# Pool-side fill of an extra SBUF tile between the row gathers of the hop and softmax passes

A Trainium2 kernel in raw Bass, reviewed for correctness before it was run.

## The reference

~~~python
import numpy as np
import jax
import jax.numpy as jnp
def _softmax(x, axis=-1):
    return jax.nn.softmax(x, axis=axis)
def _gelu(x):
    return jax.nn.gelu(x, approximate=True)
def _silu(x):
    return jax.nn.silu(x)
def _sigmoid(x):
    return jax.nn.sigmoid(x)
def _layernorm(x, axis=-1, eps=1e-05):
    m = jnp.mean(x, axis=axis, keepdims=True)
    v = jnp.var(x, axis=axis, keepdims=True)
    return (x - m) / jnp.sqrt(v + eps)
def _scatter_add(tgt, idx, src, axis=0):
    return tgt.at[idx].add(src)
def _segment_sum(src, seg, n):
    return jax.ops.segment_sum(src, seg, n)
kernel_name = 'mk_gnn_resnorm_d4_gnn_r8_0f7d98'
def setup_inputs(seed: int=0):
    np.random.seed(seed)
    _w = jnp.asarray
    def _rec_inputs():
        import jax
        import jax.numpy as jnp
        _gk = jax.random.key(seed)
        x = -0.0003713 + 1 * jax.random.normal(jax.random.fold_in(_gk, 1), (6250, 128), jnp.float32)
        src = jax.random.randint(jax.random.fold_in(_gk, 2), (100000,), 0, 6250, jnp.int32)
        dst = jax.random.randint(jax.random.fold_in(_gk, 3), (100000,), 0, 6250, jnp.int32)
        _o = jnp.argsort(dst, stable=True)
        src = src[_o]
        dst = dst[_o]
        edge_type_8 = jax.random.randint(jax.random.fold_in(_gk, 13), (100000,), 0, 8, jnp.int32)
        edge_weight = jax.random.uniform(jax.random.fold_in(_gk, 14), (100000,), jnp.float32, 0.0, 1)
        node_type_8 = jax.random.randint(jax.random.fold_in(_gk, 15), (6250,), 0, 8, jnp.int32)
        return (x, src, dst, edge_type_8, edge_weight, node_type_8)
    x, src, dst, edge_type_8, edge_weight, node_type_8 = _rec_inputs()
    def _L0_gnn_setup():
        import jax, jax.numpy as jnp
        import numpy as np
        N_NODES = 12500
        N_EDGES = 400000
        FIN = 128
        FOUT = 128
        K = 4
        key = jax.random.key(seed)
        k1, k2, k3, k4 = jax.random.split(key, 4)
        x = jax.random.normal(k1, (N_NODES, FIN), dtype=jnp.float32)
        edge_index = jax.random.randint(k2, (2, N_EDGES), 0, N_NODES, dtype=jnp.int64)
        edge_weight = jax.random.uniform(k3, (N_EDGES,), dtype=jnp.float32)
        weights = jax.random.normal(k4, (K, FIN, FOUT), dtype=jnp.float32)
        return {'x': x, 'edge_index': edge_index, 'edge_weight': edge_weight, 'weights': weights}
    _L0_gnn_all = _L0_gnn_setup()
    _L0_gnn_in = {k: v for k, v in _L0_gnn_all.items() if k in ('weights',)}
    del _L0_gnn_all
    def _L1_gnn_setup():
        import jax, jax.numpy as jnp
        import numpy as np
        N = 6250
        E = 100000
        DIN = 128
        DH = 128
        H = 8
        DK = DH // H
        TN = 8
        TE = 8
        NB = 4
        def _decomp(x, nt, w_comp, w_basis):
            T = w_comp.shape[0]
            W = (w_comp @ w_basis).reshape(T, x.shape[-1], -1)
            h_all = jnp.einsum('ni,tio->tno', x, W)
            return h_all[nt, jnp.arange(x.shape[0])]
        key = jax.random.key(seed)
        ks = jax.random.split(key, 20)
        inp = {}
        inp['node_feat'] = jax.random.normal(ks[0], (N, DIN), jnp.float32)
        inp['node_type'] = jax.random.randint(ks[1], (N,), 0, TN)
        inp['src'] = jax.random.randint(ks[2], (E,), 0, N)
        inp['dst'] = jax.random.randint(ks[3], (E,), 0, N)
        inp['edge_type'] = jax.random.randint(ks[4], (E,), 0, TE)
        s = 0.05
        for i, nm in enumerate(['k', 'q', 'v', 'a']):
            inp['w_comp_' + nm] = jax.random.normal(ks[5 + 2 * i], (TN, NB), jnp.float32) * s
            inp['w_basis_' + nm] = jax.random.normal(ks[6 + 2 * i], (NB, DIN * DH), jnp.float32) * s
        inp['relation_pri'] = jnp.ones((TE, H), jnp.float32)
        inp['relation_att'] = jax.random.uniform(ks[13], (TE, H, DK, DK), jnp.float32, -0.25, 0.25)
        inp['relation_msg'] = jax.random.uniform(ks[14], (TE, H, DK, DK), jnp.float32, -0.25, 0.25)
        inp['loop_weight'] = jax.random.uniform(ks[15], (DIN, DH), jnp.float32, -0.08, 0.08)
        inp['bias'] = jnp.zeros((DH,), jnp.float32)
        return inp
    _L1_gnn_all = _L1_gnn_setup()
    _L1_gnn_in = {k: v for k, v in _L1_gnn_all.items() if k in ('w_comp_k', 'w_basis_k', 'w_comp_q', 'w_basis_q', 'w_comp_v', 'w_basis_v', 'w_comp_a', 'w_basis_a', 'relation_pri', 'relation_att', 'relation_msg', 'loop_weight', 'bias')}
    del _L1_gnn_all
    def _L2_gnn_setup():
        import jax, jax.numpy as jnp
        import numpy as np
        N, E, F, H, C = (6250, 100000, 128, 4, 32)
        NEG_SLOPE = 0.2
        key = jax.random.key(seed)
        k0, k1, k2, k3, k4 = jax.random.split(key, 5)
        x = jax.random.normal(k0, (N, F), dtype=jnp.float32)
        edge_index = jax.random.randint(k1, (2, E), 0, N, dtype=jnp.int64)
        s_w = 1.0 / np.sqrt(F).astype(np.float32)
        W_l = jax.random.normal(k2, (H * C, F), dtype=jnp.float32) * s_w
        W_r = jax.random.normal(k3, (H * C, F), dtype=jnp.float32) * s_w
        att = jax.random.normal(k4, (H, C), dtype=jnp.float32) * (1.0 / np.sqrt(C).astype(np.float32))
        bias = jnp.zeros((H * C,), dtype=jnp.float32)
        return {'x': x, 'edge_index': edge_index, 'W_l': W_l, 'W_r': W_r, 'att': att, 'bias': bias}
    _L2_gnn_all = _L2_gnn_setup()
    _L2_gnn_in = {k: v for k, v in _L2_gnn_all.items() if k in ('W_l', 'W_r', 'att', 'bias')}
    del _L2_gnn_all
    def _L3_gnn_setup():
        import jax, jax.numpy as jnp
        import numpy as np
        N = 6250
        E = 75000
        FEAT = 128
        H = 8
        D = FEAT // H
        key = jax.random.key(seed)
        ks = jax.random.split(key, 8)
        s = 1.0 / np.sqrt(FEAT)
        inp = {'node_features': jax.random.normal(ks[0], (N, FEAT), dtype=jnp.float32), 'edge_index': jax.random.randint(ks[1], (2, E), 0, N, dtype=jnp.int64), 'Wq': jax.random.normal(ks[2], (FEAT, FEAT), dtype=jnp.float32) * s, 'bq': jnp.zeros((FEAT,), dtype=jnp.float32), 'Wk': jax.random.normal(ks[3], (FEAT, FEAT), dtype=jnp.float32) * s, 'bk': jnp.zeros((FEAT,), dtype=jnp.float32), 'Wv': jax.random.normal(ks[4], (FEAT, FEAT), dtype=jnp.float32) * s, 'bv': jnp.zeros((FEAT,), dtype=jnp.float32), 'Wo': jax.random.normal(ks[5], (FEAT, FEAT), dtype=jnp.float32) * s, 'bo': jnp.zeros((FEAT,), dtype=jnp.float32)}
        return inp
    _L3_gnn_all = _L3_gnn_setup()
    _L3_gnn_in = {k: v for k, v in _L3_gnn_all.items() if k in ('Wq', 'bq', 'Wk', 'bk', 'Wv', 'bv', 'Wo', 'bo')}
    del _L3_gnn_all
    return {'x': x, 'src': src, 'dst': dst, 'edge_type_8': edge_type_8, 'edge_weight': edge_weight, 'node_type_8': node_type_8, 'L0_gnn_weights': _L0_gnn_in['weights'], 'L1_gnn_w_comp_k': _L1_gnn_in['w_comp_k'], 'L1_gnn_w_basis_k': _L1_gnn_in['w_basis_k'], 'L1_gnn_w_comp_q': _L1_gnn_in['w_comp_q'], 'L1_gnn_w_basis_q': _L1_gnn_in['w_basis_q'], 'L1_gnn_w_comp_v': _L1_gnn_in['w_comp_v'], 'L1_gnn_w_basis_v': _L1_gnn_in['w_basis_v'], 'L1_gnn_w_comp_a': _L1_gnn_in['w_comp_a'], 'L1_gnn_w_basis_a': _L1_gnn_in['w_basis_a'], 'L1_gnn_relation_pri': _L1_gnn_in['relation_pri'], 'L1_gnn_relation_att': _L1_gnn_in['relation_att'], 'L1_gnn_relation_msg': _L1_gnn_in['relation_msg'], 'L1_gnn_loop_weight': _L1_gnn_in['loop_weight'], 'L1_gnn_bias': _L1_gnn_in['bias'], 'L2_gnn_W_l': _L2_gnn_in['W_l'], 'L2_gnn_W_r': _L2_gnn_in['W_r'], 'L2_gnn_att': _L2_gnn_in['att'], 'L2_gnn_bias': _L2_gnn_in['bias'], 'L3_gnn_Wq': _L3_gnn_in['Wq'], 'L3_gnn_bq': _L3_gnn_in['bq'], 'L3_gnn_Wk': _L3_gnn_in['Wk'], 'L3_gnn_bk': _L3_gnn_in['bk'], 'L3_gnn_Wv': _L3_gnn_in['Wv'], 'L3_gnn_bv': _L3_gnn_in['bv'], 'L3_gnn_Wo': _L3_gnn_in['Wo'], 'L3_gnn_bo': _L3_gnn_in['bo']}
def reference(x, src, dst, edge_type_8, edge_weight, node_type_8, L0_gnn_weights, L1_gnn_w_comp_k, L1_gnn_w_basis_k, L1_gnn_w_comp_q, L1_gnn_w_basis_q, L1_gnn_w_comp_v, L1_gnn_w_basis_v, L1_gnn_w_comp_a, L1_gnn_w_basis_a, L1_gnn_relation_pri, L1_gnn_relation_att, L1_gnn_relation_msg, L1_gnn_loop_weight, L1_gnn_bias, L2_gnn_W_l, L2_gnn_W_r, L2_gnn_att, L2_gnn_bias, L3_gnn_Wq, L3_gnn_bq, L3_gnn_Wk, L3_gnn_bk, L3_gnn_Wv, L3_gnn_bv, L3_gnn_Wo, L3_gnn_bo):
    import jax
    import jax.numpy as jnp
    def _L0_gnn_ref(x, edge_index, edge_weight, weights):
        import jax, jax.numpy as jnp
        import numpy as np
        N_NODES = 12500
        N_EDGES = 400000
        FIN = 128
        FOUT = 128
        K = 4
        N, d = x.shape
        Kh = weights.shape[0]
        row, col = (edge_index[0], edge_index[1])
        def spmm(z):
            return jax.ops.segment_sum(edge_weight[:, None] * z[col], row, num_segments=N)
        z = x
        y = z @ weights[0]
        for k in range(1, Kh):
            z = spmm(z)
            y = y + z @ weights[k]
        return y / jnp.sqrt(jnp.asarray(d, dtype=x.dtype))
    def _L1_gnn_ref(node_feat, node_type, src, dst, edge_type, w_comp_k, w_basis_k, w_comp_q, w_basis_q, w_comp_v, w_basis_v, w_comp_a, w_basis_a, relation_pri, relation_att, relation_msg, loop_weight, bias):
        import jax, jax.numpy as jnp
        import numpy as np
        N = 6250
        E = 100000
        DIN = 128
        DH = 128
        H = 8
        DK = DH // H
        TN = 8
        TE = 8
        NB = 4
        def _decomp(x, nt, w_comp, w_basis):
            T = w_comp.shape[0]
            W = (w_comp @ w_basis).reshape(T, x.shape[-1], -1)
            h_all = jnp.einsum('ni,tio->tno', x, W)
            return h_all[nt, jnp.arange(x.shape[0])]
        n = node_feat.shape[0]
        scale = (DH / H) ** (-0.5)
        k = _decomp(node_feat, node_type, w_comp_k, w_basis_k).reshape(n, H, DK)
        q = _decomp(node_feat, node_type, w_comp_q, w_basis_q).reshape(n, H, DK)
        v = _decomp(node_feat, node_type, w_comp_v, w_basis_v).reshape(n, H, DK)
        kt = jnp.einsum('nhi,thij->tnhj', k, relation_att)[edge_type, src]
        e = (q[dst] * kt).sum(-1) * relation_pri[edge_type] * scale
        m = jax.ops.segment_max(e, dst, num_segments=n)
        ex = jnp.exp(e - m[dst])
        denom = jax.ops.segment_sum(ex, dst, num_segments=n)
        a = ex / denom[dst]
        vt = jnp.einsum('nhi,thij->tnhj', v, relation_msg)[edge_type, src]
        agg = jax.ops.segment_sum(a[..., None] * vt, dst, num_segments=n)
        agg = agg.reshape(n, DH)
        out = _decomp(agg, node_type, w_comp_a, w_basis_a)
        out = out + node_feat @ loop_weight + bias
        return jax.nn.relu(out)
    def _L2_gnn_ref(x, edge_index, W_l, W_r, att, bias):
        import jax, jax.numpy as jnp
        import numpy as np
        N, E, F, H, C = (6250, 100000, 128, 4, 32)
        NEG_SLOPE = 0.2
        n = x.shape[0]
        x_l = (x @ W_l.T).reshape(n, H, C)
        x_r = (x @ W_r.T).reshape(n, H, C)
        loop = jnp.arange(n, dtype=edge_index.dtype)
        src = jnp.concatenate([edge_index[0], loop])
        dst = jnp.concatenate([edge_index[1], loop])
        e = jax.nn.leaky_relu(x_l[src] + x_r[dst], NEG_SLOPE)
        logits = jnp.einsum('ehc,hc->eh', e, att)
        m = jax.ops.segment_max(logits, dst, num_segments=n)
        m = jnp.where(jnp.isfinite(m), m, 0.0)
        num = jnp.exp(logits - m[dst])
        den = jax.ops.segment_sum(num, dst, num_segments=n)
        alpha = num / jnp.maximum(den[dst], 1e-16)
        out = jax.ops.segment_sum(alpha[:, :, None] * x_l[src], dst, num_segments=n)
        return out.reshape(n, H * C) + bias
    def _L3_gnn_ref(node_features, edge_index, Wq, bq, Wk, bk, Wv, bv, Wo, bo):
        import jax, jax.numpy as jnp
        import numpy as np
        N = 6250
        E = 75000
        FEAT = 128
        H = 8
        D = FEAT // H
        n = node_features.shape[0]
        src, dest = (edge_index[0], edge_index[1])
        q = (node_features @ Wq.T + bq).reshape(n, H, D)
        k = (node_features @ Wk.T + bk).reshape(n, H, D)
        v = (node_features @ Wv.T + bv).reshape(n, H, D)
        scores = jnp.einsum('ehd,ehd->eh', q[src], k[dest]) / np.sqrt(D)
        seg_max = jax.ops.segment_max(scores, src, num_segments=n)
        ex = jnp.exp(scores - seg_max[src])
        seg_sum = jax.ops.segment_sum(ex, src, num_segments=n)
        weights = ex / seg_sum[src]
        weighted_values = v[src] * weights[..., None]
        agg = jax.ops.segment_sum(weighted_values, dest, num_segments=n)
        out = agg.reshape(n, FEAT) @ Wo.T + bo
        return out
    edge_index = jnp.stack([src, dst])
    x = _layernorm(x + _L0_gnn_ref(x, edge_index, edge_weight, L0_gnn_weights), axis=-1)
    x = _layernorm(x + _L1_gnn_ref(x, node_type_8, src, dst, edge_type_8, L1_gnn_w_comp_k, L1_gnn_w_basis_k, L1_gnn_w_comp_q, L1_gnn_w_basis_q, L1_gnn_w_comp_v, L1_gnn_w_basis_v, L1_gnn_w_comp_a, L1_gnn_w_basis_a, L1_gnn_relation_pri, L1_gnn_relation_att, L1_gnn_relation_msg, L1_gnn_loop_weight, L1_gnn_bias), axis=-1)
    x = _layernorm(x + _L2_gnn_ref(x, edge_index, L2_gnn_W_l, L2_gnn_W_r, L2_gnn_att, L2_gnn_bias), axis=-1)
    x = _layernorm(x + _L3_gnn_ref(x, edge_index, L3_gnn_Wq, L3_gnn_bq, L3_gnn_Wk, L3_gnn_bk, L3_gnn_Wv, L3_gnn_bv, L3_gnn_Wo, L3_gnn_bo), axis=-1)
    return x
_drawn_inputs = setup_inputs
def setup_inputs(seed=0):
    import zlib
    import numpy as np
    out = dict(_drawn_inputs(seed))
    spreads = {'L1_gnn_relation_pri': (1.0, 0.6),
     'L1_gnn_bias': (0.0, 0.8),
     'L2_gnn_bias': (0.0, 0.1),
     'L3_gnn_bq': (0.0, 0.1),
     'L3_gnn_bk': (0.0, 2.0),
     'L3_gnn_bv': (0.0, 0.1),
     'L3_gnn_bo': (0.0, 0.1)}
    factors = {'L1_gnn_w_comp_k': 8.0,
     'L1_gnn_w_basis_k': 8.0,
     'L1_gnn_w_comp_q': 8.0,
     'L1_gnn_w_basis_q': 8.0,
     'L1_gnn_w_comp_v': 8.0,
     'L1_gnn_w_basis_v': 8.0,
     'L1_gnn_w_comp_a': 8.0,
     'L1_gnn_w_basis_a': 8.0,
     'L1_gnn_relation_att': 8.0,
     'L1_gnn_relation_msg': 8.0,
     'L1_gnn_loop_weight': 2.847}
    for name, (base, spread) in spreads.items():
        noise = np.random.default_rng([zlib.crc32(name.encode()), seed]).standard_normal(out[name].shape)
        drawn = base * np.exp(spread * noise) if base else spread * noise
        out[name] = jnp.asarray(drawn.astype(out[name].dtype))
    for name, factor in factors.items():
        out[name] = (out[name] * factor).astype(out[name].dtype)
    return out
~~~

## The kernel before

This version passed the check below.

Parts that the change does not touch are left out, as marked.

~~~python
from contextlib import ExitStack
import concourse.bass as bass
from concourse import mybir
ALU = mybir.AluOpType
ACT = mybir.ActivationFunctionType
AX = mybir.AxisListType
F32 = mybir.dt.float32
BF16 = mybir.dt.bfloat16
I32 = mybir.dt.int32
P = 128
N = 6250
E = 100000
D = 128
NBLK = -(-N // P)
NP = NBLK * P
TAIL = N - (NBLK - 1) * P
TYPES = 8
BASES = 4
G = 4
SLOTS = 4
EARLY = 16
EC = -(-E // (P * G * SLOTS)) * G * SLOTS
PADS = EC * P - E
EMAIN = E // P
HIS = NBLK + 1
CH = -(-((E + NBLK * P - 1) // P) // (G * SLOTS)) * G * SLOTS
NSLOT = CH * P
BEHIND = -(-PADS // P) * P
WINDOW = G
DEEP = 8
LEAD = 1
GROUPS = CH // G
ROUNDS = GROUPS // SLOTS
MOST_WCH = 32
PAD_ROWS = 4096
PAD_STEP, PAD_SKIP = 7, 3
CU = EC
GU = CU // G
TU = 98
QU = CU // TU
RING = 16
SPAN = TU + NBLK
assert PAD_STEP * (CH - 1) + PAD_SKIP * (P - 1) < N
AFTER = NSLOT - E
assert TU * QU == CU and RING * G == 64 and NBLK < (RING - 2) * G
NBD = NBLK + NBLK % 2
NPD = NBD * P
TQ = 104
QT = CH // TQ
SPARE = SLOTS * G
BIG = 1.0e30
EPS = 1e-5
TINY = 1e-16
# ... lines 54 to 62 left out
def tools(nc, k, ctx, phase):
    def sb(name, shape, dt=F32):
        return ctx.enter_context(nc.sbuf_tensor(f"{phase}_{name}", shape, dt))
    def ps(name, shape, dt=F32):
        return ctx.enter_context(nc.psum_tensor(f"{phase}_{name}", shape, dt))
    def sem(name):
        semaphore = nc.alloc_semaphore(f"{phase}_{name}")
# ... lines 70 to 74 left out
def meet(nc, k, shared, name):
    arrived = nc.alloc_semaphore(f"{name}_arrived")
# ... lines 77 to 756 left out
    sb, ps, sem = tools(nc, k, stack, name)
    half = CH // 2
    lst = sb("lst", [TU, QU, P * 4])
    chosen = sb("chosen", [TU, QU, SPAN])
    zero = sb("zero", [TU, half], BF16)
    before = sb("before", [TU, QU, 4])
    starts = sb("starts", [TU, QU, P])
    changed = sb("changed", [1, CH])
    breaks_sb = sb("breaks_sb", [TQ, QT, P], BF16)
    end = sb("end", [1, P], BF16)
    picked = ps("picked", [P, 2, 512])
    turned = ps("turned", [TQ, 2, 512], BF16)
    led = sem("led")
    loaded = sem("loaded")
    chosen_ok = sem("chosen_ok")
    found = sem("found")
    picked_ok = sem("picked_ok")
    taken = sem("taken")
    turned_ok = sem("turned_ok")
    flagged = sem("flagged")
    stored = sem("stored")
    by_edge = lst[:].rearrange("p q (e f) -> p q e f", f=4)
    rows_before = table[LEAD - 1:LEAD - 1 + CU * P, :].rearrange("(q p e) f -> p q e f", q=QU, e=P)[:, :, 0, :]
    @shared.sync
    def _(sp):
        sp.dma_start(lst[:], table[LEAD:LEAD + CU * P, :].rearrange("(q p e) f -> p q (e f)", q=QU, e=P)).then_inc(loaded, 16)
        sp.dma_start(before[:], rows_before).then_inc(led, 16)
        sp.wait_ge(flagged, 3)
        sp.dma_start(breaks[0:NSLOT].rearrange("(q p e) -> p q e", q=QT, e=P), breaks_sb[:]).then_inc(stored, 16)
        sp.dma_start(breaks[NSLOT:NSLOT + P].rearrange("(a b) -> a b", a=1), end[:]).then_inc(stored, 16)
        sp.wait_ge(stored, 32)
    @shared.tensor
    def _(pe):
        pe.wait_ge(chosen_ok, 1)
        pe.wait_ge(found, 2)
        pick_columns(nc, picked, zero, lambda q: starts[:, q, :], chosen).then_inc(picked_ok, 1)
        pe.wait_ge(taken, 2)
        for q in range(QT):
            last = nc.tensor.transpose(turned[:, q // 4, q % 4 * P:(q % 4 + 1) * P], o.begins[:, q * TQ:(q + 1) * TQ], k.identb[:])
        last.then_inc(turned_ok, 1)
    @shared.vector
    def _(dve):
        nc.vector.memset(end[:], -BIG).then_inc(flagged, 1)
        nc.vector.memset(changed[:, 0:1], 1.0)
        nc.vector.tensor_tensor(changed[:, 1:CH], o.block_base[0:1, 1:CH], o.block_base[0:1, 0:CH - 1], ALU.not_equal)
        nc.vector.memset(zero[:], 0.0)
        for q in range(QU):
            hi = min(CH, TU * q + SPAN)
            last = nc.vector.tensor_scalar(chosen[:, q, 0:hi - TU * q], o.chunk[0:TU, TU * q:hi], o.chunk_no[0:TU, q:q + 1],
                                           None, ALU.is_equal)
        last.then_inc(chosen_ok, 1)
        dve.wait_ge(loaded, 16)
        nc.vector.tensor_tensor(starts[:, :, 1:P], by_edge[:, :, 1:P, 0], by_edge[:, :, 0:P - 1, 0],
                                ALU.not_equal).then_inc(found, 1)
        dve.wait_ge(led, 16)
        nc.vector.tensor_tensor(starts[:, :, 0:1], by_edge[:, :, 0:1, 0], before[:, :, 0:1], ALU.not_equal).then_inc(found, 1)
        dve.wait_ge(picked_ok, 1)
        nc.vector.tensor_copy(o.begins[:].rearrange("p (h c) -> p h c", h=2), picked[:, :, 0:half]).then_inc(taken, 1)
        dve.wait_ge(taken, 1)
        nc.vector.tensor_tensor(o.begins[0:1, :], o.begins[0:1, :], changed[:], ALU.max).then_inc(taken, 1)
        dve.wait_ge(turned_ok, 1)
        for h in range(2):
            nc.vector.tensor_scalar(breaks_sb[:, 4 * h:4 * h + 4, :], turned[:, h, :].rearrange("p (q e) -> p q e", q=4), -BIG,
                                    None, ALU.mult).then_inc(flagged, 1)
        nc.vector.memset(o.begins[0:1, 0:CH:o.stretch], 1.0)
def hop(nc, k, o, table_in, table_out, name, tally=None, rank=None, shared=None, listed=None, early=None):
    with ExitStack() as ctx:
        sb, ps, sem = tools(nc, k, ctx, name)
        total = sb("total", [P, NBLK, D])
        odd = k.x[:, 0:NBLK, :]
        rows = sb("rows", [P, RING * G, D])
        weighted = sb("weighted", [P, SLOTS, G, P])
        sums = ps("sums", [P, 2, G, D])
        got = [sem(f"got{s}") for s in range(RING)]
        landed = sem("landed")
        hot = sem("hot")
        summed = sem("summed")
        added = sem("added")
        joined = sem("joined")
        stored = sem("stored")
        running = sem("running")
        placed = sem("placed")
        if early is not None:
            sent = sem("sent")
        pieces = [slice(n * NBLK // 7, (n + 1) * NBLK // 7) for n in range(7)]
        if tally is not None:
            tally_hi = sb("tally_hi", [P, 2, G, HIS], BF16)
            tally_lo = sb("tally_lo", [P, 2, G, P], BF16)
            zero = sb("zero", [P, P], BF16)
            tallies = ps("tallies", [HIS, P])
            zeroed = sem("zeroed")
            marked = sem("marked")
            tallied = sem("tallied")
        ranking = 0
        if rank is not None:
            keys, rec, first_place, next_place, places, at_column, groups = rank
            ranking = groups // (DEEP // 2)
            assert ranking * (DEEP // 2) == groups
            oh_hi = sb("oh_hi", [P, SLOTS, G, HIS], BF16)
            oh_lo = sb("oh_lo", [P, SLOTS, G, P], BF16)
            oh_lo_t = sb("oh_lo_t", [P, 2, G, P])
            next_sb = sb("next_sb", [P, 2, HIS])
            picked = sb("picked", [P, G, HIS])
            same = sb("same", [P, G, P])
            base = sb("base", [P, 2, G])
            earlier = sb("earlier", [P, 2, G])
            column = sb("column", [P, 2, G])
            next_ps = ps("next_ps", [P, 512])
            turned = ps("turned", [P, 2, G, P], BF16)
            nexts = ps("nexts", [P, 2, G, P])
            keyrow = ps("keyrow", [P, G, P])
            taken = sem("taken")
            onehots = sem("onehots")
            turned_ok = sem("turned_ok")
            lo_t = sem("lo_t")
            rows_ok = sem("rows_ok")
            next_ready = sem("next_ready")
            next_copied = sem("next_copied")
            looked = sem("looked")
            matched = sem("matched")
            ranked = sem("ranked")
        rounds = GROUPS // DEEP
        block = open_block(nc, ctx, shared)
        def all_rounds(engine, body, between=None):
            body(0, True, ranking > 0)
            if ranking > 1:
                with engine.Fori(1, ranking) as i:
                    body(i, False, True)
            if between is not None:
                between()
            with engine.Fori(max(ranking, 1), rounds) as i:
                body(i, False, False)
        if rank is not None:
            @block.scalar
            def _(act):
                def turn_onehots(r, b):
                    act.wait_ge(turned_ok, r + 1)
                    act.wait_ge(looked, r * G + G)
                    nc.scalar.copy(oh_lo_t[:, b, :, :], turned[:, b, 0:G, :]).then_inc(lo_t, 1)
                def a_group(r, b):
                    act.wait_ge(matched, r + 1)
                    nc.scalar.copy(column[:, b, :], rec[:, bass.ds(at_column + r * G, G), 0:1]
                                   .rearrange("p g a -> p (g a)")).then_inc(taken, 1)
                    for g in range(G):
                        if g == G - 1:
                            turn_onehots(r + 1, 1 - b)
                        act.wait_ge(next_ready, r * G + g + 1)
                        act.wait_ge(looked, r * G + g + 2 * G - 1)
                        nc.scalar.copy(next_sb[:, g % 2, :], next_ps[:, 0:HIS]).then_inc(next_copied, 1)
                turn_onehots(0, 0)
                with act.Fori(0, groups // 2) as i:
                    for b in range(2):
                        a_group(i * 2 + b, b)
                act.wait_ge(next_ready, groups * G + 1)
                nc.scalar.copy(next_place[:], next_ps[:, 0:HIS])
        @block.gpsimd
        def _(pool):
            if listed is not None:
                pool.wait_ge(listed, 2)
            for n in range(GU):
                s = n % RING
                if n >= RING:
                    pool.wait_ge(summed, n - RING + 2 + NBLK // G + SLOTS)
                    pool.sem_inc(running, 1)
                for g in range(G):
                    c = n * G + g
                    nc.gpsimd.indirect_dma_start(rows[:, s * G + g, :], None, table_in,
                                                 bass.IndirectOffsetOnAxis(ap=o.gather[:, c:c + 1], axis=0),
                                                 ).then_inc(got[s], 16)
            if early is not None:
                sorted_table, count = early
                pool.wait_ge(placed, 1)
                for c in range(count):
                    nc.gpsimd.indirect_dma_start(sorted_table, bass.IndirectOffsetOnAxis(ap=places[:, c:c + 1], axis=0),
                                                 rec[:, c, :], None).then_inc(sent, 16)
                pool.wait_ge(sent, 16 * count)
        @block.tensor
        def _(pe):
            def rank_columns(r, s, half):
                b = s % 2
                if half == 0:
                    pe.wait_ge(lo_t, r + 1)
                    pe.wait_ge(ranked, r + 1)
                for g in range(2 * half, 2 * half + 2):
                    pe.wait_ge(next_copied, r * G + g + 1)
                    nc.tensor.matmul(next_ps[:, 0:HIS], oh_lo[:, s, g, :], oh_hi[:, s, g, :], start=False,
                                     stop=False, skip_group_check=True).then_inc(next_ready, 1)
                    nc.tensor.matmul(nexts[:, b, g, 0:HIS], oh_lo_t[:, b, g, :], next_sb[:, g % 2, :], start=True,
                                     stop=True).then_inc(looked, 1)
                    if g == 0:
                        pe.wait_ge(taken, r + 1)
                        pe.wait_ge(onehots, r + 2)
                        pe.wait_ge(matched, r + 2)
                        for h in range(G):
                            last = nc.tensor.transpose(keyrow[:, h, :], column[:, b, h:h + 1].to_broadcast([P, P]),
                                                       k.ident[:])
                        last.then_inc(rows_ok, 1)
                        for h in range(G):
                            last = nc.tensor.transpose(turned[:, 1 - b, h, :], oh_lo[:, (s + 1) % SLOTS, h, :], k.identb[:])
                        last.then_inc(turned_ok, 1)
            def a_round(i, first, ranks):
                for s in range(DEEP):
                    b = s % 2
                    n = i * DEEP + s
                    slots = load_blocks(nc, pe.engine, o.slot[:, bass.ds(n * G, G)], G, RING * G - 1)
                    need = pe.value_load(o.need[:, bass.ds(n, 1)], min_val=1, max_val=GU)
                    pe.wait_ge(landed, need)
                    pe.wait_ge(hot, n + 1)
                    pe.wait_ge(added, (n + 1) * G)
                    for g in range(G):
                        last = nc.tensor.matmul(sums[:, b, g, :], weighted[:, s % SLOTS, g, :],
                                                rows[:, bass.ds(slots[g], 1), :], start=True, stop=True)
                    last.then_inc(summed, 1)
                    if tally is not None:
                        pe.wait_ge(marked, n + 1)
                        for g in range(G):
                            last = nc.tensor.matmul(tallies[:], tally_hi[:, b, g, :], tally_lo[:, b, g, :], start=False,
                                                    stop=False, skip_group_check=True)
                        last.then_inc(tallied, 1)
                    if ranks:
                        rank_columns(i * (DEEP // 2) + s // 2, s // 2, s % 2)
            pe.sem_inc(summed, SLOTS)
            if tally is not None:
                pe.sem_inc(tallied, 2)
                pe.wait_ge(zeroed, 1)
                nc.tensor.matmul(tallies[:], zero[:, 0:HIS], zero[:], start=True, stop=False, skip_group_check=True)
            if rank is not None:
                pe.sem_inc(looked, 2 * G)
                rows_first = (k.ident[:], first_place[:])
                turned_first = (first_place[:], k.ident[0:HIS, 0:HIS])
                nc.tensor.matmul(next_ps[:, 0:HIS], *(rows_first if first_place.shape[0] == P else turned_first), start=True,
                                 stop=False, skip_group_check=True).then_inc(next_ready, 1)
                pe.wait_ge(onehots, 1)
                for h in range(G):
                    last = nc.tensor.transpose(turned[:, 0, h, :], oh_lo[:, 0, h, :], k.identb[:])
                last.then_inc(turned_ok, 1)
            all_rounds(pe, a_round)
        @block.vector
        def _(dve):
            def weigh(n, s):
                for g in range(G):
                    c = bass.ds(n * G + g, 1)
# ... lines 999 to 1061 left out
                        if s % 2 == 1:
                            rank_same(r, s // 2)
                        elif not (first and s == 0):
                            rank_pick(r - 1, (s // 2 - 1) % SLOTS)
            def last_pick():
                rank_pick(groups - 1, (groups - 1) % SLOTS).then_inc(placed, 1)
            all_rounds(dve, a_round, last_pick if rank is not None else None)
            for n in (GROUPS - 2, GROUPS - 1):
                add(n, n % 2)
            dve.wait_ge(added, GROUPS * G + 2 * G)
            for here in pieces:
                nc.vector.tensor_tensor(total[:, here, :], total[:, here, :], odd[:, here, :], ALU.add).then_inc(joined, 1)
            if tally is not None:
                dve.wait_ge(tallied, GROUPS + 2)
                nc.vector.tensor_copy(tally[1][:], tallies[:])
        @block.sync
        def _(sp):
            home = table_out.rearrange("(b p) f -> p b f", p=P)
            for n in range(GU):
                sp.wait_ge(got[n % RING], (n // RING + 1) * 16 * G)
                sp.sem_inc(landed, 1)
            for n, here in enumerate(pieces):
                sp.wait_ge(joined, n + 1)
                sp.dma_start(home[:, here, :], total[:, here, :]).then_inc(stored, 16)
            sp.wait_ge(stored, 16 * len(pieces))
    return placed
def scatter_ranked(nc, k, shared, rec, places, table, name, placed, begin, nodes_in, types_in, mixed_hops, normed,
                   weighed, mixed_bases):
    sent = [nc.alloc_semaphore(f"{name}_sent{s}") for s in range(SLOTS)]
    k.semaphores.extend(sent)
    @shared.gpsimd
    def _(pool):
        def behind_dense(c):
            if c == 48:
                pool.wait_ge(nodes_in, 4)
            if c == 96:
                pool.wait_ge(types_in, 4)
            if c >= 104 and (c - 104) % 7 == 0 and (c - 104) // 7 < BATCHES:
                pool.wait_ge(mixed_hops, 2 + (c - 104) // 7 + 1)
            if c == 188:
                pool.wait_ge(normed, 4)
            if c == 208:
                pool.wait_ge(weighed, 4)
            if c >= 216 and (c - 216) % 16 == 0 and (c - 216) // 16 * 3 + 3 <= NBD:
                pool.wait_ge(mixed_bases, (c - 216) // 16 * 3 + 3)
        pool.wait_ge(placed, 1)
        for c in range(begin, EC):
            behind_dense(c - begin)
            nc.gpsimd.indirect_dma_start(table, bass.IndirectOffsetOnAxis(ap=places[:, c:c + 1], axis=0),
                                         rec[:, c, :], None).then_inc(sent[c % SLOTS], 16)
        for s in range(SLOTS):
            pool.wait_ge(sent[s], 16 * ((EC - begin) // SLOTS))
def softmax_pass(nc, k, o, index, table, row, head, values_at, spread, att, peaks, total, reload, loops, wg, name, beside=(),
                 ringed=False):
    heads = D // head
    strips = P // heads
    wch = wg * G
    windows = GROUPS // wg
    lag = wg + 6
    batch = 16 // wg
    rows_by = P if att is None else P + D
    per = wch // strips
    length = per * P
    at = D if values_at is not None else 0
    sums_of = heads * (2 if peaks else 1)
    width = at + sums_of
    hots = lag + 2
    ring = lag + 1 if values_at is not None else RING if ringed else 4
    with ExitStack() as ctx:
        sb, ps, sem = tools(nc, k, ctx, name)
        rows = sb("rows", [P, ring, G, row])
        onehot = sb("onehot", [P, hots, G, P], BF16)
        onehot_t = sb("onehot_t", [P, 2, G, P])
        onehot_f = sb("onehot_f", [P, 2, G, P])
        deep = head if att is None else head + 1
        pair = sb("pair", [P, 2, G, heads, deep])
        terms = sb("terms", [P, 2, G, width]) if at else None
        scores = sb("scores", [P, 2, per, strips, heads])
        weights = sb("weights", [P, 2, wch, sums_of])
        brk = sb("brk", [P, windows, length + 1], BF16)
        low = sb("low", [P, 2, windows])
        flags = sb("flags", [P, 2, windows, strips], BF16)
        zero = sb("zero", [P, max(P, 2 * width)], BF16)
        of_head = sb("of_head", [P, heads])
        of_head_b = sb("of_head_b", [P, heads], BF16)
        of_strip = sb("of_strip", [P, strips])
        head_rows = sb("head_rows", [heads, P])
        top = sb("top", [P, length])
        ends = sb("ends", [P, 2, strips])
        come = sb("come", [P, 2])
        picked = sb("picked", [P, 2, strips])
        carry = sb("carry", [heads, 1 + windows * strips])
        breaks_in = sb("breaks_in", [heads, 2 * strips])
        carry_back = sb("carry_back", [heads, strips + 1])
        first_place = sb("first_place", [heads, windows])
        first_hot = sb("first_hot", [heads, P])
        gap = sb("gap", [heads, 1])
        factor = sb("factor", [heads, 1])
        change = sb("change", [heads, sums_of])
        turned = ps("turned", [P, 2 * G, P], BF16)
        own = ps("own", [P, 2, G, D])
        sums = ps("sums", [P, G, 256])
        line = ps("line", [P, 512 // length, length])
        if length <= P:
            forth, back, forth2 = line[:, 2, :], line[:, 3, :], line[:, 2, :]
        else:
            forth, back, forth2 = (sb(way, [P, length])[:] for way in ("forth", "back", "forth2"))
        numbers = ps("numbers", [P, 512])
        small = ps("small", [P, 512])
        got = [sem(f"got{s}") for s in range(ring)]
        landed = sem("landed")
        running = sem("running")
        loaded = [sem(f"loaded{n}") for n in range(2)]
        hot = sem("hot")
        turned_ok = sem("turned_ok")
        copied = sem("copied")
        spread_ok = sem("spread_ok")
        paired = sem("paired")
        joined = sem("joined")
        scored = sem("scored")
        weighed = sem("weighed")
        widened = sem("widened")
        summed = sem("summed")
        added = sem("added")
        d = sem("d")
        ready = sem("ready")
        made = sem("made")
        lined = sem("lined")
        ended = sem("ended")
        crossed = sem("crossed")
        carried = sem("carried")
        came = sem("came")
        topped = sem("topped")
        gapped = sem("gapped")
        turned_back = sem("turned_back")
        lowered = sem("lowered")
        raised = sem("raised")
        factored = sem("factored")
        changed = sem("changed")
        factors_ok = sem("factors_ok")
        rescaled = sem("rescaled")
        reloaded = sem("reloaded")
        kept = sem("kept")
        block = ctx.enter_context(nc.Block())
        slots = GROUPS + lag + 2
        last_own = GROUPS + 1 - lag
        other_sums = own[:].rearrange("p b (x g) f -> p (b x) (g f)", x=2)
        brk_h = o.breaks
        def sums_of_group(m):
            return other_sums if m >= last_own and (m - last_own) % 2 == 0 else sums
        def window(n, r):
            w, rest = divmod(n - r, wg)
            return w if rest == 0 and 0 <= w < windows else None
        @block.sync
        def _(sp):
            for n, here in enumerate((slice(0, batch), slice(batch, windows))):
                count = here.stop - here.start
                for s in range(strips):
                    sp.dma_start(brk[s * heads:(s + 1) * heads, here, :],
                                 brk_h[s * length:s * length + NSLOT].rearrange("(a w l) -> a w l", a=1, l=wch * P)
                                 [:, here, 0:length + 1].to_broadcast([heads, count, length + 1])).then_inc(loaded[n], 16)
            for tile, home, inward in beside:
                sp.dma_start(*((tile, home) if inward else (home, tile))).then_inc(kept, 16)
            for n in range(GU if ringed else 0):
                sp.wait_ge(got[n % RING], (n // RING + 1) * 16 * G)
                sp.sem_inc(landed, 1)
            if beside:
                sp.wait_ge(kept, 16 * len(beside))
            if reload is not None:
                tile, home = reload
                sp.wait_ge(scored, GROUPS)
                sp.dma_start(tile, home).then_inc(reloaded, 16)
                sp.wait_ge(reloaded, 16)
        @block.gpsimd
        def _(pool):
            for n in range(GU if ringed else GROUPS):
                s = n % ring
                if n >= ring:
                    pool.wait_ge(weighed if at else scored, n - ring + 1 + (NBLK // G if ringed else 0))
                    pool.sem_inc(running, 1)
                for g in range(G):
                    c = n * G + g
                    nc.gpsimd.indirect_dma_start(rows[:, s, g, :], None, table,
                                                 bass.IndirectOffsetOnAxis(ap=index[:, c:c + 1], axis=0),
                                                 ).then_inc(got[s], 16)
        @block.scalar
        def _(act):
            def window_of(t):
                return t // wg, t % wg * G
            for n in range(slots):
                m = n - lag
                if n < GROUPS:
                    act.wait_ge(turned_ok, n + 1)
                    if n >= 2:
                        act.wait_ge(spread_ok, n - 1)
                    nc.scalar.copy(onehot_t[:, n % 2, :, :], turned[:, 0:G, :]).then_inc(copied, 1)
                if 0 <= m < GROUPS:
                    w, c = window_of(m)
                    act.wait_ge(hot, m + 1)
                    if m >= 2:
                        act.wait_ge(summed, m - 1)
                    if at:
                        act.wait_ge(raised, w + 1)
                        nc.scalar.copy(terms[:, m % 2, :, at:width], weights[:, w % 2, c:c + G, :])
                    nc.scalar.copy(onehot_f[:, m % 2, :, :], onehot[:, m % hots, :, :]).then_inc(widened, 1)
                t = n - 1
                if att is not None and 0 <= t < GROUPS:
                    act.wait_ge(spread_ok, t + 1)
                    if t >= 2:
                        act.wait_ge(scored, t - 1)
                    nc.scalar.copy(pair[:, t % 2, :, :, head:deep].rearrange("p g h a -> p g (h a)"),
                                   rows[:, t % ring, :, D:D + heads]).then_inc(joined, 1)
                w = window(n, wg + 4)
                if w is not None:
                    act.wait_ge(gapped, w + 1)
                    if w >= 2:
                        act.wait_ge(changed, w - 1)
                    nc.scalar.activation(factor[:], gap[:], ACT.Exp).then_inc(factored, 1)
                w = window(n, wg + 5)
                if w is not None:
                    act.wait_ge(lowered, w + 1)
                    mine = weights[:, w % 2, :, 0:heads]
                    nc.scalar.activation(mine, mine, ACT.Exp).then_inc(raised, 1)
        @block.tensor
        def _(pe):
            pe.wait_ge(ready, 1)
            nc.tensor.transpose(small[0:heads, 0:P], of_head[:], k.ident[:])
            nc.tensor.matmul(small[0:heads, P:P + windows], k.ident[:, 0:1].to_broadcast([P, heads]),
                             o.place[:, 0:CH:wch], start=True, stop=True).then_inc(made, 1)
            for n in range(slots):
                if n < GROUPS:
                    b = n % 2
                    pe.wait_ge(hot, n + 1)
                    if n >= 1:
                        pe.wait_ge(copied, n)
                    for g in range(G):
                        last = nc.tensor.transpose(turned[:, g, :], onehot[:, n % hots, g, :], k.identb[:])
                    last.then_inc(turned_ok, 1)
                t = n - 1
                if 0 <= t < GROUPS:
                    b = t % 2
                    blocks = load_blocks(nc, pe.engine, o.block[:, t * G:(t + 1) * G], G)
                    pe.wait_ge(copied, t + 1)
                    if t >= 2:
                        pe.wait_ge(paired, t - 1)
                    if att is not None:
                        pe.wait_ge(got[t % ring], (t // ring + 1) * 16 * G)
                    for g in range(G):
                        last = nc.tensor.matmul(own[:, b, g, :], onehot_t[:, b, g, :], spread[:, bass.ds(blocks[g], 1), :],
                                                start=True, stop=(att is None))
                        if att is not None:
                            last = nc.tensor.matmul(own[:, b, g, :], k.ident[:], rows[:, t % ring, g, 0:D],
                                                    start=False, stop=True)
                    last.then_inc(spread_ok, 1)
                m = n - lag - 1
                if 0 <= m < GROUPS:
                    within = load_blocks(nc, pe.engine, o.within[:, m * G:(m + 1) * G], G, G - 1)
                    into = sums_of_group(m)
# ... lines 1320 to 1783 left out
PIECE = 10
PIECES = NBD // PIECE
assert PIECES * PIECE == NBD
BATCH = 5
BATCHES = NBD // BATCH
# ... lines 1789 to 2638 left out
def graph_network(nc, a, out):
    k = Shared()
    k.semaphores = []
    with ExitStack() as ctx:
        def sb(name, shape, dt=F32):
            return ctx.enter_context(nc.sbuf_tensor(f"k_{name}", shape, dt))
        def dram(name, shape, dt=F32):
            return nc.dram_tensor(name, shape, dt, kind="Internal").ap()
# ... lines 2647 to 2652 left out
        k.numbers = sorting.enter_context(nc.psum_tensor("k_numbers", [P, 512], F32))[:, 0:P]
# ... lines 2654 to 2669 left out
        mix = relational.enter_context(nc.sbuf_tensor("k_mix", [P, NBD, 4 * BASES], F32))
# ... lines 2671 to 2677 left out
        with ExitStack() as sort:
            k.before = sort.enter_context(nc.sbuf_tensor("k_before", [P, P], F32))
            k.ones = sort.enter_context(nc.sbuf_tensor("k_ones", [P, P], F32))
            make_constants(nc, k)
            by_dst.block_base = sort.enter_context(nc.sbuf_tensor("dst_block_base", [P, CH], F32))
            by_src.weight = sort.enter_context(nc.sbuf_tensor("src_weight", [P, CH + SPARE], F32))
            rec = sort.enter_context(nc.sbuf_tensor("rec", [P, EC, 4], F32))
            places = sort.enter_context(nc.sbuf_tensor("dst_places", [P, EC], I32))
            by_src.block_base = sort.enter_context(nc.sbuf_tensor("src_block_base", [P, CH], F32))
            by_src.chunk_no = sort.enter_context(nc.sbuf_tensor("src_chunk_no", [P, QU], F32))
            by_src.chunk = sort.enter_context(nc.sbuf_tensor("src_chunk", [P, CH], F32))
            with ExitStack() as unsorted:
                keys = unsorted.enter_context(nc.sbuf_tensor("keys", [P, 2, CH], F32))
                counts = unsorted.enter_context(nc.sbuf_tensor("counts", [HIS, P], F32))
                with ExitStack() as by_source:
                    with ExitStack() as scatter:
                        src_keys = scatter.enter_context(nc.sbuf_tensor("src_keys", [P, 2, CH], F32))
                        src_rec = scatter.enter_context(nc.sbuf_tensor("src_rec", [P, EC, 4], F32))
                        load_edges(nc, k, a["src"], [a["dst"], a["edge_weight"]], src_rec, src_keys, by_src.sorted, "src_load")
                        histogram(nc, k, src_keys, counts, "src_count")
                        first_place = scatter.enter_context(nc.sbuf_tensor("src_first_place", [HIS, P], F32))
# ... lines 2699 to 2711 left out
                first_place = unsorted.enter_context(nc.sbuf_tensor("dst_first_place", [HIS, P], F32))
                next_place = unsorted.enter_context(nc.sbuf_tensor("dst_next_place", [P, HIS], F32))
# ... lines 2714 to 2728 left out
            with unblocked as dense:
                def tmp(name, shape, dt=F32):
                    return dense.enter_context(nc.sbuf_tensor(f"l1_{name}", shape, dt))
# ... lines 2732 to 2762 left out
        with ExitStack() as layer:
            total = layer.enter_context(nc.sbuf_tensor("l1_total", [P, NBLK - 1 + G, D + HEADS1], F32))
# ... lines 2765 to 2770 left out
        with ExitStack() as layer:
            def tmp(name, shape, dt=F32):
                return layer.enter_context(nc.sbuf_tensor(f"l2_{name}", shape, dt))
# ... lines 2774 to 2782 left out
        with ExitStack() as layer:
            def tmp(name, shape, dt=F32):
                return layer.enter_context(nc.sbuf_tensor(f"l3_{name}", shape, dt))
            keys = tmp("keys", [P, NBD, D])
            with ExitStack() as softmax:
                total = softmax.enter_context(nc.sbuf_tensor("l3_softmax_sums", [P, NBLK - 1 + G, 2 * HEADS3], F32))
                queries = softmax.enter_context(nc.sbuf_tensor("l3_queries", [P, NBD, D], F32))
                with ExitStack() as projected:
                    pairs = projected.enter_context(nc.sbuf_tensor("l3_keys_values", [P, NBD, 2 * D], F32))
# ... lines 2792 to 2803 left out
def kernel(**inputs):
# ... lines 2805 to 2810 left out
    for name, value in inputs.items():
        array = _np.ascontiguousarray(value)
        arrays[f"in_{name}"] = array
        handles[name] = nc.dram_tensor(f"in_{name}", array.shape, _mybir.dt.from_np(array.dtype),
                                       kind="ExternalInput").ap()
    out = nc.dram_tensor("out_x", (N, D), F32, kind="ExternalOutput").ap()
# ... lines 2817 to 2820 left out
~~~

## The change

The passes `hop` and `softmax_pass`, which gather rows through GpSimd, each get a small tile, `spare`, of 256 floats per partition. After every second group of four indirect gathers, GpSimd also clears that tile. This places a fixed amount of ordinary GpSimd work between the descriptor-generating instructions and leaves the data flow and every semaphore count as they were.

~~~diff
--- before.py
+++ after.py
@@ -825,8 +825,9 @@
         total = sb("total", [P, NBLK, D])
         odd = k.x[:, 0:NBLK, :]
         rows = sb("rows", [P, RING * G, D])
         weighted = sb("weighted", [P, SLOTS, G, P])
+        spare = sb("spare", [P, 256])
         sums = ps("sums", [P, 2, G, D])
         got = [sem(f"got{s}") for s in range(RING)]
         landed = sem("landed")
         hot = sem("hot")
@@ -922,8 +923,10 @@
                     c = n * G + g
                     nc.gpsimd.indirect_dma_start(rows[:, s * G + g, :], None, table_in,
                                                  bass.IndirectOffsetOnAxis(ap=o.gather[:, c:c + 1], axis=0),
                                                  ).then_inc(got[s], 16)
+                if n % 2:
+                    nc.gpsimd.memset(spare[:], 0.0)
             if early is not None:
                 sorted_table, count = early
                 pool.wait_ge(placed, 1)
                 for c in range(count):
@@ -1130,8 +1133,9 @@
     with ExitStack() as ctx:
         sb, ps, sem = tools(nc, k, ctx, name)
         rows = sb("rows", [P, ring, G, row])
         onehot = sb("onehot", [P, hots, G, P], BF16)
+        spare = sb("spare", [P, 256])
         onehot_t = sb("onehot_t", [P, 2, G, P])
         onehot_f = sb("onehot_f", [P, 2, G, P])
         deep = head if att is None else head + 1
         pair = sb("pair", [P, 2, G, heads, deep])
@@ -1243,8 +1247,10 @@
                     c = n * G + g
                     nc.gpsimd.indirect_dma_start(rows[:, s, g, :], None, table,
                                                  bass.IndirectOffsetOnAxis(ap=index[:, c:c + 1], axis=0),
                                                  ).then_inc(got[s], 16)
+                if n % 2:
+                    nc.gpsimd.memset(spare[:], 0.0)
         @block.scalar
         def _(act):
             def window_of(t):
                 return t // wg, t % wg * G
~~~

## The check

The check is the build for the chip, then a run in the instruction-level simulator with its race detector on. The run must end, and the outputs must be finite and agree with the reference within bounds. The ways it can end:

A. it passes
B. a data race: two accesses to the same memory (SBUF, PSUM or DRAM) that nothing orders, a PSUM bank conflict among them
C. a semaphore race: a wait that different increments can meet, or an increment or clear that is not ordered with a wait and can change what the wait sees
D. deadlock or hang: instructions wait on each other for ever, whether the build finds the cycle, the simulator stops, or the run times out
E. NaN or inf turns up in an output or on the way
F. wrong values: finite, but they differ from the reference by more than the check allows
G. a read of memory that was never written or still holds another tile's data, or an access out of bounds
H. the build refuses the kernel: no space, an operand or instruction that the hardware rules do not allow, or a check of the builder such as low-precision accumulation
I. the chip stops the program with an error

## The review, before the run

**Data flow.** `spare` is written by `nc.gpsimd.memset(spare[:], 0.0)` and by nothing else, and no shown instruction reads it. No operand of a gather, matmul or vector instruction changed. If the tile fits and its writes are ordered, the outputs are those of the earlier version.

**Semaphores.** The memset carries no `then_inc`, and no wait was added. `GU` is 196, so `hop` adds 98 memsets at n = 1, 3, …, 195. `softmax_pass` adds 98 when ringed and 104 otherwise (`GROUPS` = 208). Each `got[s]` still gains 4 × 16 per use, matching `(n // RING + 1) * 16 * G`. `running`, `summed`, `weighed` and `scored` are untouched. GpSimd only reaches its next wait slightly later, and a memset waits on no other engine's semaphore, so no cycle can form.

**Repeated writes of one tile.** Successive memsets overwrite the same bytes without a wait between them. All of them run on GpSimd over the same 128 partitions. The Trainium skill's GPSIMD Engine Reference says each core owns 16 fixed partitions and works through its share in order. The hazard it names is a read of partitions that another core wrote. A memset reads nothing, so each core only follows itself, with equal values. A detector that demanded a semaphore for any same-engine overwrite would object. The earlier kernel already issues back-to-back overlapping writes from one engine, such as the four matmuls into `tallies[:]`, though TensorE accumulation may be treated apart.

**End of a phase.** The memset at n = 195 is signalled to nobody, and the tile is freed when `ctx` closes. In `softmax_pass`, `nc.Block()` is entered last and therefore closes before the tiles are freed. `hop` may run in a shared block through `open_block(nc, ctx, shared)`, so a later phase could take the same bytes. The earlier version already ends phases with unsignalled compute writes: `nc.scalar.copy(next_place[:], next_ps[:, 0:HIS])` and `nc.vector.tensor_copy(tally[1][:], tallies[:])`. Later phases must consume those results, so the phase boundary has to order finished compute work. It should cover GpSimd as well, but `meet` and `open_block` are not shown.

**Start of a phase.** GpSimd already writes `rows` early, behind `listed` or the block's start. `spare` lies 25,088 + 32,768 + 8,192 = 66,048 bytes into the hop's tiles. An overlap with a tile that an earlier phase still uses seems unlikely.

**Space.** The tile costs 1 KiB per partition. A hop's main tiles take about 64.5 KiB, and ranking adds about 13 KiB. For a softmax with 8 heads, `wg` = 4 and `row` = 256 (assumed values), `rows` takes 11 × 4 × 256 × 4 = 45,056 bytes, `onehot` 12,288 and `brk` 13,416, for about 97 KiB in all. `l1_total` adds 27.6 KiB, and node features and queries up to 25 KiB each. Index arrays come on top, at about 3.3 KiB each for `CH` = 832. The usable budget is about 208 KiB. The `reload` and `beside` arguments and the `odd = k.x[...]` alias show that space is managed closely. The hidden allocations leave the margin unknown, so this place deserves the least trust.

**Operand rules.** GpSimd memset into SBUF is a normal operation. `[P, 256]` fp32 is a legal tile, and no PSUM is involved. Names are prefixed per phase, so `spare` should not collide.

**Port sharing.** VectorE and GpSimd can block each other for one instruction on their shared SBUF ports, which affects time only.

**Numerics and uninitialised reads.** Neither changes: the tile is never read, and zero is finite.

Chances: A 70%, B 13%, C 1%, D 2%, E 0.5%, F 1%, G 1%, H 11%, I 0.5%.

Forecast: A.

## The result

The version failed with a data race.

~~~text
RaceCondition: Single-core race (core 0)
WRITE(hop0_spare) without proper synchronization with prior op WRITE(hop0_spare) which is Pool instruction #1010, but this WRITE is only synchronized with Pool instructions through #1001.
Prior Instruction I-2118 :  PL Memset out=[dt.float32@hop0_spare_set:[[256, 128], [1, 256]]] mode=Const constant=0 
Current Instruction I-2143 :  PL Memset out=[dt.float32@hop0_spare_set:[[256, 128], [1, 256]]] mode=Const constant=0 
~~~

## The repair

A later version passed the same check. Against the failing version:

~~~diff
--- before.py
+++ after.py
@@ -831,18 +831,19 @@
         got = [sem(f"got{s}") for s in range(RING)]
         landed = sem("landed")
         hot = sem("hot")
         summed = sem("summed")
         added = sem("added")
         joined = sem("joined")
         stored = sem("stored")
         running = sem("running")
         placed = sem("placed")
+        rested = sem("rested")
         if early is not None:
             sent = sem("sent")
         pieces = [slice(n * NBLK // 7, (n + 1) * NBLK // 7) for n in range(7)]
         if tally is not None:
             tally_hi = sb("tally_hi", [P, 2, G, HIS], BF16)
             tally_lo = sb("tally_lo", [P, 2, G, P], BF16)
             zero = sb("zero", [P, P], BF16)
             tallies = ps("tallies", [HIS, P])
             zeroed = sem("zeroed")
@@ -919,19 +920,21 @@
                 if n >= RING:
                     pool.wait_ge(summed, n - RING + 2 + NBLK // G + SLOTS)
                     pool.sem_inc(running, 1)
                 for g in range(G):
                     c = n * G + g
                     nc.gpsimd.indirect_dma_start(rows[:, s * G + g, :], None, table_in,
                                                  bass.IndirectOffsetOnAxis(ap=o.gather[:, c:c + 1], axis=0),
                                                  ).then_inc(got[s], 16)
                 if n % 2:
-                    nc.gpsimd.memset(spare[:], 0.0)
+                    if n > 1:
+                        pool.wait_ge(rested, n // 2)
+                    nc.gpsimd.memset(spare[:], 0.0).then_inc(rested, 1)
             if early is not None:
                 sorted_table, count = early
                 pool.wait_ge(placed, 1)
                 for c in range(count):
                     nc.gpsimd.indirect_dma_start(sorted_table, bass.IndirectOffsetOnAxis(ap=places[:, c:c + 1], axis=0),
                                                  rec[:, c, :], None).then_inc(sent, 16)
                 pool.wait_ge(sent, 16 * count)
         @block.tensor
         def _(pe):
@@ -1128,19 +1131,18 @@
     at = D if values_at is not None else 0
     sums_of = heads * (2 if peaks else 1)
     width = at + sums_of
     hots = lag + 2
     ring = lag + 1 if values_at is not None else RING if ringed else 4
     with ExitStack() as ctx:
         sb, ps, sem = tools(nc, k, ctx, name)
         rows = sb("rows", [P, ring, G, row])
         onehot = sb("onehot", [P, hots, G, P], BF16)
-        spare = sb("spare", [P, 256])
         onehot_t = sb("onehot_t", [P, 2, G, P])
         onehot_f = sb("onehot_f", [P, 2, G, P])
         deep = head if att is None else head + 1
         pair = sb("pair", [P, 2, G, heads, deep])
         terms = sb("terms", [P, 2, G, width]) if at else None
         scores = sb("scores", [P, 2, per, strips, heads])
         weights = sb("weights", [P, 2, wch, sums_of])
         brk = sb("brk", [P, windows, length + 1], BF16)
         low = sb("low", [P, 2, windows])
@@ -1242,20 +1244,18 @@
                 s = n % ring
                 if n >= ring:
                     pool.wait_ge(weighed if at else scored, n - ring + 1 + (NBLK // G if ringed else 0))
                     pool.sem_inc(running, 1)
                 for g in range(G):
                     c = n * G + g
                     nc.gpsimd.indirect_dma_start(rows[:, s, g, :], None, table,
                                                  bass.IndirectOffsetOnAxis(ap=index[:, c:c + 1], axis=0),
                                                  ).then_inc(got[s], 16)
-                if n % 2:
-                    nc.gpsimd.memset(spare[:], 0.0)
         @block.scalar
         def _(act):
             def window_of(t):
                 return t // wg, t % wg * G
             for n in range(slots):
                 m = n - lag
                 if n < GROUPS:
                     act.wait_ge(turned_ok, n + 1)
                     if n >= 2:
~~~

## Which parts matter

Each of these was run through the same check:

- only the part of the repair at lines 840 to 840 (from `if early is not None:`) of the failing version: failed with a data race, as before
- only the part of the repair at lines 1251 to 1252 (from `if n % 2:`) of the failing version: failed with a data race, as before
- the repair without its part at lines 928 to 928 (from `nc.gpsimd.memset(spare[:], 0.0)`) of the failing version: failed with a data race, as before
- the repair without its part at lines 1137 to 1137 (from `spare = sb("spare", [P, 256])`) of the failing version: passed the check

## Why

The fault is in `hop`, in the two added lines `if n % 2:` and `nc.gpsimd.memset(spare[:], 0.0)`. Every odd trip writes the whole of one tile, allocated once as `spare = sb("spare", [P, 256])`. The memset carries no `then_inc`, so no semaphore reports its completion to the next trip. The next memset writes the same bytes with only program order behind the earlier one. The race detector did not accept program order on GpSimd as ordering for these two writes.

The message says this directly. Both instructions are `PL Memset` with the identical access pattern on `hop0_spare`. The prior one is Pool instruction #1010, and the current one is synchronized with Pool only through #1001.

The numbers fit the first pair, at n = 1 and n = 3. Trips 0 and 1 hold eight gathers, so the memset at n = 1 is the ninth Pool instruction of the loop. If each gather counts once, #1010 is that memset and #1001 is the last Pool instruction before the loop. Between n = 1 and n = 3 GpSimd waits on nothing, because the only wait in the loop stands under `if n >= RING:` and `RING` is 16. The second memset then knows only what GpSimd had seen on entry. This count is a reading of the message. The tool names no trip.

The gathers between the two memsets do not help. Their `.then_inc(got[s], 16)` reports the landing of a gather, not the end of a memset.

The repair that decides is at the memset line. It becomes `nc.gpsimd.memset(spare[:], 0.0).then_inc(rested, 1)`, preceded by `pool.wait_ge(rested, n // 2)` for n > 1. Before odd trip n, the memsets at 1, 3, …, n − 2 have been issued, which is (n − 1)/2 = n // 2 of them. So n = 3 waits for 1, and n = 195 waits for 97 of 98. Each wait is met only when every earlier memset has completed. This is a real order, not a silenced check. The repair without this part failed with a data race, as before.

The line `rested = sem("rested")` only supplies the semaphore, and alone it failed with the race. Dropping `spare` from `softmax_pass` is not needed: the repair that kept that tile passed.

Removing the memset from `softmax_pass` is not sufficient, since alone it failed with the race. Whether it is needed is not shown. That memset has the same form: one tile, every odd trip, no increment. By the same rule it should be refused once the hop is ordered, but the hop repair with the softmax memset left in place was not run. Nor was a softmax memset with its own semaphore. The repair deletes that work instead of ordering it.

The passing version never waits for the last increment of `rested`, so the end of the phase needed no further wait to satisfy the check.

## On a chip

Probably only the checker objects: the Trainium skill's GPSIMD Engine Reference says core k serves the same 16 partitions in every instruction and takes up the next after finishing its share, and the code writes the same zero each time into a tile that no printed line reads. The same page says that consecutive Pool instructions are not a barrier between the cores, so the pattern would not be safe for a following Pool instruction that reads partitions another core wrote. No run on a chip is shown.

## The review in hindsight

The review found the exact place, under "Repeated writes of one tile", and noted that no wait stands between the memsets. It even wrote "A detector that demanded a semaphore for any same-engine overwrite would object", then gave B only 13%.

The step that went wrong was to close the suspicion with "each core only follows itself, with equal values". That argues about the chip, while the check asks whether anything orders the two accesses. The detector ignores that the values are equal. The other support, the four matmuls into `tallies[:]`, is TensorE accumulation, and the review itself doubted that it carried over.

The printed code held a closer precedent. VectorE writes `o.begins` with `.then_inc(taken, 1)`, then executes `dve.wait_ge(taken, 1)` before its own next write to `o.begins`. That second instruction also reads the tile, so the match is not exact, but it shows this kernel, at that place, putting a semaphore between dependent instructions of one engine. The added memset had no counterpart to it.

## What to carry to other kernels

When a change adds a repeated write to a single scratch tile, treat each repetition as a conflict with the one before, even on the same engine (TensorE matmuls apart), with the same constant and with no reader. For GpSimd, look for a completion increment on the earlier instruction, or on a GpSimd compute instruction after it, and a wait on it, or an explicit drain, before the overwriting one; program order did not satisfy the detector here. Count the wait value per trip so that it can be met only when all earlier writes are done. An argument that the overlap is harmless on the chip does not answer a check that asks for ordering.
